# A change to a kernel

A Trainium2 kernel in raw Bass. Each change is traced through the code before it is run; then its result is given, and at the end why.

## The inputs

From the reference program:

~~~python
kernel_name = 'mk_macaron_d2_jaxref_r4_c2dba2'
~~~

The reference program's inputs, by name, type and shape:

~~~text
L0_attn_x: float32 [2, 2048, 256]
L0_attn_Wq: float32 [256, 256]
L0_attn_Wk: float32 [256, 256]
L0_attn_Wv: float32 [256, 256]
L0_attn_Wo: float32 [256, 256]
L0_attn_Wa: float32 [256, 16]
L0_attn_ba: float32 [16]
L0_attn_Wb: float32 [256, 16]
L0_attn_bb: float32 [16]
L0_attn_Wgd: float32 [256, 128]
L0_attn_Wgu: float32 [128, 256]
L0_attn_rms_w: float32 [16, 16]
L0_attn_qcw: float32 [256, 4]
L0_attn_qcb: float32 [256]
L0_attn_kcw: float32 [256, 4]
L0_attn_kcb: float32 [256]
L0_attn_vcw: float32 [256, 4]
L0_attn_vcb: float32 [256]
L0_ffn_gate_w: float32 [8, 256]
L0_ffn_gate_b: float32 [8]
L0_ffn_expert_w: float32 [8, 256, 256]
L0_ffn_expert_b: float32 [8, 256]
L1_attn_Wq: float32 [256, 256]
L1_attn_bq: float32 [256]
L1_attn_Wk: float32 [256, 256]
L1_attn_bk: float32 [256]
L1_attn_Wv: float32 [256, 256]
L1_attn_bv: float32 [256]
L1_attn_Wo: float32 [256, 256]
L1_attn_bo: float32 [256]
L1_attn_Whel: float32 [16, 64, 16]
L1_attn_bhel: float32 [16, 64]
L1_ffn_prototypes: float32 [32, 256]
L1_ffn_B: float32 [32, 16, 256]
L1_ffn_A: float32 [32, 256, 16]
L1_ffn_bias: float32 [32, 256]
L1_ffn_temp: float32 []
~~~

## The kernel

This version passes the check below. Parts that the changes do not touch are left out, as marked.

~~~python
import math
from contextlib import ExitStack
import concourse.bass as bass
from concourse import mybir
F32 = mybir.dt.float32
F16 = mybir.dt.float16
BF16 = mybir.dt.bfloat16
U32 = mybir.dt.uint32
ALU = mybir.AluOpType
ACT = mybir.ActivationFunctionType
AX = mybir.AxisListType
P = 128
# ... lines 13 to 15 left out
D = 256
CT = D // P
BLK = 512
# ... lines 19 to 23 left out
class Scope:
# ... lines 25 to 28 left out
    def __exit__(self, *error):
# ... lines 30 to 32 left out
        return self.stack.__exit__(*error)
    def sb(self, name, shape, dtype=F32):
        return self.stack.enter_context(self.nc.sbuf_tensor(f"{self.stage}_{name}", shape, dtype))
    def ps(self, name, shape, dtype=F32):
        return self.stack.enter_context(self.nc.psum_tensor(f"{self.stage}_{name}", shape, dtype))
    def sem(self, name):
        self.semaphores.append(self.nc.alloc_semaphore(f"{self.stage}_{name}"))
        return self.semaphores[-1]
def tokens(i, size=BLK):
    return bass.ds(i * size, size)
def over_tiles(ap, tiles):
    return ap.unsqueeze(1).broadcast_to([ap.shape[0], tiles, ap.shape[1]])
# ... lines 45 to 59 left out
def layer_norm(nc, c, stage, xn, sums, parts=None, x_loaded=None):
    x, mean_matrix = c["x"], c["mean_matrix"]
    SLOTS = 4
    with Scope(nc, stage) as s:
        mean = s.ps("mean", [P, 2, BLK])
        var = s.ps("var", [P, 2, BLK])
# ... lines 66 to 72 left out
        with nc.Block() as block:
# ... lines 74 to 93 left out
            def _(act):
                nc.scalar.preload_act_table_set(LOG_EXP_SET)
                for n in range(NBLK + 4):
# ... lines 97 to 109 left out
                    if n >= 4 and parts is not None:
                        m = n - 4
                        act.wait_ge(normed, (m + 1) * CT)
                        nc.scalar.activation(parts[:, 0, :, tokens(m)], xn[:, :, tokens(m)], ACT.Copy).then_inc(high_ready, 1)
# ... lines 114 to 142 left out
def gated_experts(nc, c, dram, stage, x_loaded=None):
    E = dram["gate_w"].shape[2]
    x = c["x"]
    with Scope(nc, stage) as s:
# ... lines 147 to 165 left out
        logit_sum = s.ps("logit_sum", [P, B * E])
        pre = s.ps("pre", [P, 4, BLK])
# ... lines 168 to 175 left out
        with nc.Block() as block:
            @block.sync
            def _(sp):
                for tile, table in ((gate_w, "gate_w"), (gate_b, "gate_b")):
                    sp.dma_start(tile[:], dram[table]).then_inc(tables_loaded, 16)
# ... lines 181 to 187 left out
            def _(pe):
# ... lines 189 to 193 left out
                pe.sem_inc(pre_ready, CREDIT)
# ... lines 195 to 208 left out
            def _(act):
# ... lines 210 to 213 left out
                act.sem_inc(hidden_ready, CREDIT)
                def high_weights(pair, slot):
                    act.wait_ge(expert_loaded[slot], (pair + 1) * 16)
                    act.wait_ge(pre_ready, (pair * 2 + slot + 1) * PER_EXPERT)
                    nc.scalar.activation(weights[:, slot, 0].rearrange("p t d -> p (t d)"), expert[:, slot, 0:CT * D], ACT.Copy).then_inc(high_ready, 1)
# ... lines 219 to 239 left out
            def _(dve):
                dve.wait_ge(tables_loaded, 32)
                nc.vector.tensor_reduce(pooled[:], sums[:].rearrange("p c (b n) -> p c b n", b=B), AX.X, ALU.add).then_inc(gate_step, 1)
# ... lines 243 to 248 left out
                nc.vector.scalar_tensor_tensor(logits[:], logit_sum[:].rearrange("p (b e) -> p b e", b=B), float(D) / T,
                                               over_tiles(gate_b[:], B), ALU.mult, ALU.add).then_inc(gate_step, 1)
# ... lines 251 to 261 left out
                nc.vector.tensor_reduce(total[:], chosen[:], AX.X, ALU.add).then_inc(gate_step, 1)
# ... lines 263 to 268 left out
                dve.sem_inc(added, SLOTS)
                with dve.Fori(0, E // 2) as pair:
                    for u in range(2):
                        for n in range(NBLK):
                            for o in range(CT):
# ... lines 274 to 277 left out
                                nc.vector.scalar_tensor_tensor(x[:, o, tokens(n)], hidden[:, k % SLOTS],
                                                               gate[:, b, bass.ds(pair * 2 + u, 1)], x[:, o, tokens(n)],
                                                               ALU.mult, ALU.add).then_inc(added, 1)
def prototype_mixture(nc, c, dram, stage, result=None):
# ... lines 282 to 287 left out
    with Scope(nc, stage) as s:
# ... lines 289 to 321 left out
        d2 = s.ps("d2", [P, 2, BLK])
        turned = s.ps("turned", [P, 2, BLK])
        low_sum = s.ps("low_sum", [P, 2, BLK])
        out = s.ps("out", [P, 2, BLK])
# ... lines 326 to 337 left out
        with nc.Block() as block:
            @block.sync
            def _(sp):
                for tile, table in ((proto, "proto"), (proto_rows, "proto_rows"), (temp, "temp"), (numbers, "numbers"), (down, "proto_B"),
                                    (up, "proto_A"), (bias, "proto_bias"), (spread, "proto_spread")):
                    sp.dma_start(tile[:], dram[table]).then_inc(loaded, 16)
# ... lines 344 to 420 left out
            def _(pool):
                for i, (table, parts) in enumerate(TABLES):
                    pool.wait_ge(tables_high, i + 1)
                    nc.gpsimd.tensor_tensor(parts[:, 1], table[:], parts[:, 0], ALU.subtract).then_inc(tables_rest, 1)
# ... lines 425 to 429 left out
            def _(act):
# ... lines 431 to 439 left out
                for table, parts in TABLES:
                    nc.scalar.activation(parts[:, 0], table[:], ACT.Copy).then_inc(tables_high, 1)
                nc.scalar.activation(spread_exact[:], spread[:], ACT.Copy).then_inc(tables_high, 1)
                act.wait_ge(route_step, 2 + 2 * TILES)
                nc.scalar.activation(ratio[:], gap[:], ACT.Exp).then_inc(ratio_ready, 1)
                for n in range(NBLK):
                    act.wait_ge(mix_turned_ready, n + 1)
                    nc.scalar.activation(mix_parts[:, 0, tokens(n)], mix_turned[0:NP, n % 2], ACT.Copy).then_inc(mix_high_ready, 1)
                act.sem_inc(wide_ready, AHEAD)
                with act.Fori(0, NBLK // 2) as pair:
                    for k in range(2 * RT):
# ... lines 451 to 453 left out
                        nc.scalar.activation(wide[:, k % 2], wide_sum[:, k % 2], ACT.Copy).then_inc(wide_ready, 1)
                        act.wait_ge(low_ready, count + 1 + AHEAD)
                        act.wait_ge(used, count + 1)
                        nc.scalar.activation(low_parts[:, 0, k % 4], low[:, k % 2], ACT.Copy).then_inc(low_high_ready, 1)
            @block.vector
            def _(dve):
# ... lines 460 to 471 left out
                for n in range(NBLK):
                    dve.wait_ge(d2_ready, n + 1)
                    nc.vector.tensor_scalar(dist[:, tokens(n)], d2[0:NP, n % 2], p2[:, 0:1], 0.0, ALU.add, ALU.max).then_inc(clamped_ready, 1)
# ... lines 475 to 488 left out
                nc.vector.tensor_scalar(share[:, 1], ratio[:], 1.0, None, ALU.add).then_inc(route_step, 1)
# ... lines 490 to 495 left out
                for rank in range(2):
                    nc.vector.tensor_tensor(picked[:, rank], numbers[:].unsqueeze(1).broadcast_to([P, TILES, NP]),
                                            whichf[:, :, rank:rank + 1].broadcast_to([P, TILES, NP]), ALU.is_equal).then_inc(route_step, 1)
                dve.wait_ge(route_step, done + 7)
                for rank in range(2):
                    nc.vector.tensor_tensor(picked[:, rank], picked[:, rank],
                                            share[:, rank].unsqueeze(2).broadcast_to([P, TILES, NP]), ALU.mult).then_inc(route_step, 1)
                dve.wait_ge(route_step, done + 9)
                nc.vector.tensor_tensor(picked[:, 0], picked[:, 0], picked[:, 1], ALU.add).then_inc(picked_ready, 1)
# ... lines 505 to 508 left out
                dve.sem_inc(low_ready, AHEAD)
                dve.sem_inc(used, CREDIT)
                dve.sem_inc(added, CT)
                dve.sem_inc(low_rest_ready, AHEAD)
                with dve.Fori(0, NBLK // 2) as pair:
                    for k in range(2 * RT + 1):
# ... lines 515 to 519 left out
                        if k > 0 and k % RT == 0:
                            n = pair * 2 + k // RT - 1
                            dve.wait_ge(used, (n + 1) * RT + CREDIT)
                            for o in range(CT):
                                nc.vector.tensor_tensor(x[:, o, tokens(n)], x[:, o, tokens(n)], out[:, o], ALU.add).then_inc(added, 1)
HEADS = 16
HD = D // HEADS
# ... lines 527 to 533 left out
MAX_ROW = HX + 3 * HD
V_SCALE = 16.0
PROB_SCALE = 256.0
ONES = 2 * HD
V_COLS = ONES + 1
def project_qkv(nc, c, dram, stage, xn, qk, v):
    with Scope(nc, stage) as s:
# ... lines 541 to 547 left out
        acc = s.ps("acc", [P, 4, BLK])
# ... lines 549 to 557 left out
        with nc.Block() as block:
            @block.sync
            def _(sp):
                for tile, table in ((w_qk, "att_w_qk"), (w_v, "att_w_v"), (b_qk, "att_b_qk"), (b_v, "att_b_v")):
                    sp.dma_start(tile[:], dram[table]).then_inc(loaded, 16)
                for r in range(len(steps) // HALF):
                    w, tile, n = steps[r * HALF]
                    rows = w * BH * HD + (n // HALF) * D + tile * P
# ... lines 566 to 596 left out
            def _(dve):
# ... lines 598 to 608 left out
                for i in range(N // P):
                    k = len(steps) + i
                    dve.wait_ge(acc_ready, k + 1)
                    nc.vector.tensor_tensor(v_sum[:, i % 2], acc[:, k % 4, 0:D], b_v[:], ALU.add).then_inc(v_ready, 1)
# ... lines 613 to 615 left out
                    nc.vector.tensor_scalar(columns[:, :, 0:HD], by_head, V_SCALE, None, ALU.mult).then_inc(v_step, 1)
                    dve.wait_ge(v_step, 2 * i + 1)
                    nc.vector.scalar_tensor_tensor(columns[:, :, HD:ONES], by_head, V_SCALE, columns[:, :, 0:HD],
                                                   ALU.mult, ALU.subtract).then_inc(v_step, 1)
                nc.vector.memset(v[:, :, :, ONES], V_SCALE)
def helical_features(nc, c, dram, stage, qk):
# ... lines 622 to 625 left out
    STEPS = T // BLK
# ... lines 627 to 629 left out
    with Scope(nc, stage) as s:
# ... lines 631 to 643 left out
        acc = s.ps("acc", [P, ACC, 2, BLK])
        more_squares = s.ps("more_squares", [P, 2, BLK])
# ... lines 646 to 654 left out
        def choose(row):
            at = slice(row, row + COMBOS)
            return chosen[at], c["identity"][at, at].unsqueeze(2).broadcast_to([COMBOS, COMBOS, BLK])
        with nc.Block() as block:
# ... lines 659 to 689 left out
            def _(act):
# ... lines 691 to 707 left out
                nc.scalar.activation(*choose(PART_ROWS[1]), ACT.Copy).then_inc(chosen_ready, 1)
# ... lines 709 to 714 left out
            def _(dve):
                def split_bias():
# ... lines 717 to 722 left out
                    for number, row in enumerate(PART_ROWS):
                        at = slice(row, row + COMBOS)
                        left = turned[at]
                        for part in range(number):
# ... lines 727 to 738 left out
                def square_sum(k):
# ... lines 740 to 742 left out
                    nc.vector.tensor_tensor(norm_sq[:, k % 2], more_squares[:, k % 2], squares[:, k % 2], ALU.add).then_inc(norm_ready, 1)
# ... lines 744 to 770 left out
def head_attention(nc, c, dram, stage, v):
    with Scope(nc, stage) as s:
# ... lines 773 to 784 left out
        scores = s.ps("scores", [P, 2, T // 2])
        peek = s.ps("peek", [P, 2, BLK])
        out = s.ps("out", [P, 2, BLK])
# ... lines 788 to 795 left out
        STEPS = 2 * QT
# ... lines 797 to 806 left out
        W_CREDIT, H_CREDIT, R_CREDIT, K_CREDIT, O_CREDIT = 2 * STEPS, 4, 4, 2, 2
# ... lines 808 to 815 left out
        with nc.Block() as block:
            @block.sync
            def _(sp):
                hel, dot = dram["att_hel"], dram["att_dot"]
                def load(quad, slot):
                    head = quad * SLOTS + slot
                    at_q, at_k = bass.ds(head * PAIRS, PAIRS), bass.ds(head * PAIRS + BH * PAIRS, PAIRS)
                    for parity in range(2):
                        rows = slice(parity * PAIRS, (parity + 1) * PAIRS)
                        more_rows = slice(HX + parity * PAIRS, HX + (parity + 1) * PAIRS)
                        for tile, rows_of, number, source in (
# ... lines 827 to 829 left out
                            sp.dma_start(tile[rows_of, slot, number], source).then_inc(loaded[slot], 16)
                    for part, (q_part, k_part) in enumerate(((0, 0), (0, 1), (1, 0))):
                        rows = slice(HX + part * HD, HX + (part + 1) * HD)
                        sp.dma_start(q[rows, slot, 0], dot[q_part, bass.ds(head * HD, HD)]).then_inc(loaded[slot], 16)
                        sp.dma_start(k[rows, slot, 0], dot[k_part, bass.ds(head * HD + BH * HD, HD)]).then_inc(loaded[slot], 16)
# ... lines 835 to 838 left out
                def store_out(quad, slot, half):
                    head = quad * SLOTS + slot
                    sp.wait_ge(out_copied, head * 2 + half + 1 + O_CREDIT)
                    for j in (1, 0):
                        queries = tokens(half * 2 + j)
                        for part in range(2):
                            sp.dma_start(dram["att_o"][part, bass.ds(head * HD, HD), queries], out_copy[j * WIDE + part * HD:j * WIDE + (part + 1) * HD, half]
# ... lines 846 to 867 left out
            def _(pool):
                for slot in range(SLOTS):
                    nc.gpsimd.memset(v_head[:, slot, :, V_COLS:], 0.0)
                pool.sem_inc(rest_b_ready, R_CREDIT)
# ... lines 872 to 881 left out
            def _(pe):
# ... lines 883 to 895 left out
                def score(quad, slot, step):
# ... lines 897 to 901 left out
                    for number, rows in ((1, P), (0, MAX_ROW + 1)):
                        for j in range(2):
                            mm = nc.tensor.matmul(scores[:, step % 2, tokens(j)], k[0:rows, slot, number, tile * P:(tile + 1) * P],
                                                  q[0:rows, slot, number, tokens(half * 2 + j)], start=number == 1, stop=number == 0)
# ... lines 906 to 932 left out
                pe.sem_inc(weighed, W_CREDIT)
# ... lines 934 to 944 left out
            def _(act):
# ... lines 946 to 953 left out
                def copy_out(head, half):
                    act.wait_ge(weighed, head * STEPS + (half + 1) * QT + W_CREDIT)
                    act.wait_ge(out_stored[half], head * 96 + 1)
                    nc.scalar.activation(out_copy[:, half], out[:, half], ACT.Copy).then_inc(out_copied, 1)
# ... lines 958 to 963 left out
                act.sem_inc(high_ready, H_CREDIT)
                act.sem_inc(out_copied, O_CREDIT)
# ... lines 966 to 971 left out
            def _(dve):
                def read_peeks(quad, slot, numbers):
                    head = quad * SLOTS + slot
                    for m in numbers:
# ... lines 976 to 978 left out
                        nc.vector.tensor_reduce(maxima[:, m:m + 1], peek[:, m % 2], AX.X, ALU.max).then_inc(peek_read, 1)
                def shifts(quad, slot):
                    head = quad * SLOTS + slot
                    dve.wait_ge(peek_read, (head + 1) * PEEKS + K_CREDIT)
                    nc.vector.tensor_reduce(tile_max[:], maxima[:].rearrange("p (t b) -> p t b", b=4), AX.X, ALU.max).then_inc(max_step, 1)
                def shift_rows(quad, slot, first=False):
# ... lines 985 to 989 left out
                    nc.vector.tensor_scalar(shift_row[:], out[0:QT, 0, 0:P], -LOGIT_SCALE, math.log(PROB_SCALE), ALU.mult, ALU.add
# ... lines 991 to 1010 left out
                dve.sem_inc(peek_read, K_CREDIT)
                dve.sem_inc(max_step, 1)
                dve.sem_inc(rest_a_ready, R_CREDIT)
                for half in range(2):
                    dve.sem_inc(out_stored[half], 1)
# ... lines 1016 to 1025 left out
def project_out(nc, c, dram, stage):
    x = c["x"]
    ROWS = P // BH
    with Scope(nc, stage) as s:
# ... lines 1030 to 1034 left out
        acc = s.ps("acc", [P, 2, CT, BLK])
# ... lines 1036 to 1038 left out
        with nc.Block() as block:
            @block.sync
            def _(sp):
# ... lines 1042 to 1045 left out
                for b in range(B):
                    for tile in range(CT):
                        first = b * HEADS + tile * HEADS // CT
                        sp.dma_start(inv[:, tile, b * T:(b + 1) * T],
                                     dram["att_inv"][first:first + HEADS // CT].unsqueeze(1).broadcast_to([HEADS // CT, HD, T])).then_inc(inv_loaded[b], 16)
# ... lines 1051 to 1072 left out
            def _(dve):
                def add(n):
                    for o in range(CT):
                        dve.wait_ge(acc_ready, n * CT + o + 1)
                        nc.vector.scalar_tensor_tensor(x[:, o, tokens(n)], acc[:, n % 2, o], b_o[:, o:o + 1], x[:, o, tokens(n)],
                                                       ALU.add, ALU.add).then_inc(added, 1)
# ... lines 1079 to 1081 left out
                for n in range(NBLK):
# ... lines 1083 to 1085 left out
                    nc.vector.tensor_tensor(parts[:, 0, :, tokens(n)], parts[:, 0, :, tokens(n)], parts[:, 1, :, tokens(n)], ALU.add).then_inc(whole, 1)
# ... lines 1087 to 1090 left out
                    if n >= 1:
                        add(n - 1)
                add(NBLK - 1)
def helical_attention(nc, c, dram, stage):
    dram["att_dot"] = nc.dram_tensor("att_dot", (2, 2 * BH * HD, T), F16, kind="Internal").ap()
    dram["att_hel"] = nc.dram_tensor("att_hel", (2, 2, 2 * BH * PAIRS, T), F16, kind="Internal").ap()
    dram["att_o"] = nc.dram_tensor("att_o", (2, BH * HD, T), F32, kind="Internal").ap()
# ... lines 1098 to 1113 left out
QUARTERS = 4
JQ = 16 // QUARTERS
SPAN = 64
CHUNK = 8
CHUNKS = SPAN // CHUNK
SOLVE, MIX = 0, CHUNK * CHUNK
K_IN = MIX + CHUNK * CHUNK
K_OUT = K_IN + CHUNK * HD
Q_IN = K_OUT + CHUNK * HD
DECAY = Q_IN + CHUNK * HD
RECORD = DECAY + 1
def delta_gates(nc, c, dram, stage, xn):
    with Scope(nc, stage) as s:
# ... lines 1127 to 1133 left out
        acc = s.ps("acc", [P, 2, BLK])
        acc_down = s.ps("acc_down", [P, 2, BLK])
        acc_up = s.ps("acc_up", [P, 2, CT, BLK])
        loaded, ab_sum, ab_ready, ab_clipped = s.sem("loaded"), s.sem("ab_sum"), s.sem("ab_ready"), s.sem("ab_clipped")
        down_sum, down_ready, up_sum, gate_ready, stored = s.sem("down_sum"), s.sem("down_ready"), s.sem("up_sum"), s.sem("gate_ready"), s.sem("stored")
        with nc.Block() as block:
            @block.sync
            def _(sp):
                for tile, table in ((w_ab, "delta_w_ab"), (b_ab, "delta_b_ab"), (w_down, "delta_w_down"), (w_up, "delta_w_up")):
                    sp.dma_start(tile[:], dram[table]).then_inc(loaded, 16)
# ... lines 1144 to 1193 left out
def delta_projections(nc, c, dram, stage, xn, qkv):
    with Scope(nc, stage) as s:
# ... lines 1196 to 1198 left out
        acc = s.ps("acc", [P, 4, BLK])
# ... lines 1200 to 1204 left out
        with nc.Block() as block:
# ... lines 1206 to 1222 left out
            def _(act):
# ... lines 1224 to 1230 left out
                for r in range(len(rounds)):
                    if r >= 2:
                        act.wait_ge(tap_done, (r - 1) * PER_ROUND)
                    for n in range(NBLK):
                        act.wait_ge(acc_ready, r * NBLK + n + 1)
                        at = TAPS - 1 + n % HALF * BLK
                        nc.scalar.activation(pre[:, r % 2, n // HALF, at:at + BLK], acc[:, (r * NBLK + n) % 4], ACT.Copy).then_inc(pre_ready, 1)
                        if n % HALF == HALF - 1:
# ... lines 1239 to 1241 left out
                            nc.scalar.activation(qkv[:, w, tile, b * T:(b + 1) * T], pre[:, r % 2, b, 0:T], ACT.Copy,
# ... lines 1243 to 1247 left out
            def _(dve):
                nc.vector.memset(pre[:, :, :, 0:TAPS - 1], 0.0).then_inc(zeroed, 1)
                for r, (w, tile) in enumerate(rounds):
                    for tap in range(1, TAPS):
                        for b in range(B):
# ... lines 1253 to 1257 left out
                            nc.vector.scalar_tensor_tensor(part, pre[:, r % 2, b, tap:tap + T], taps[:, w, tile, tap:tap + 1], part,
                                                           ALU.mult, ALU.add).then_inc(tap_done, 1)
def delta_normalise(nc, c, dram, stage, qkv):
    with Scope(nc, stage) as s:
# ... lines 1262 to 1264 left out
        sums = s.ps("sums", [P, 2, BLK])
# ... lines 1266 to 1316 left out
def delta_chunks(nc, c, dram, stage, number):
    PARTS = P // BH
    RUNS = T // SPAN // PARTS // 2
    N_CHUNKS = RUNS * CHUNKS
    C = CHUNK
    with Scope(nc, stage) as s:
        kq = s.sb("kq", [P, 2, RUNS, HD, SPAN])
# ... lines 1324 to 1327 left out
        terms = s.sb("terms", [P, 4, CHUNKS, C, HD])
        own_terms = s.sb("own_terms", [P, 2, CHUNKS, C, HD])
        solve_terms = s.sb("solve_terms", [P, N_CHUNKS, C - 1, C - 1])
        record = s.sb("record", [P, 2, CHUNKS, RECORD])
# ... lines 1332 to 1345 left out
        def multiply_row(engine, out, run, w, t):
            return engine.tensor_tensor(out[:, :, 0:t + w], by_token(0, run)[:, :, 0:t + w],
                                        by_token(w, run)[:, :, t].unsqueeze(2).broadcast_to([P, CHUNKS, t + w, HD]), ALU.mult)
        with nc.Block() as block:
            @block.sync
            def _(sp):
                for b in range(B):
                    for part in range(PARTS):
                        at = slice((b * PARTS + part) * HEADS, (b * PARTS + part + 1) * HEADS)
                        first = (part * 2 + number) * RUNS
                        for w, name in enumerate(("delta_k", "delta_q")):
                            sp.dma_start(kq[at, w].rearrange("p r i t -> p r (i t)"),
                                         dram[name][b, first:first + RUNS].rearrange("r (h i) t -> h r (i t)", i=HD)).then_inc(loaded, 16)
                            sp.dma_start(ab[at, w], dram["delta_ab"][b, w * HEADS:(w + 1) * HEADS, first * SPAN:(first + RUNS) * SPAN]).then_inc(loaded, 16)
                for run in range(RUNS):
# ... lines 1361 to 1363 left out
                    for b in range(B):
                        for part in range(PARTS):
                            at = slice((b * PARTS + part) * HEADS, (b * PARTS + part + 1) * HEADS)
                            sp.dma_start(dram["delta_record"][b, (part * 2 + number) * RUNS + run], record[at, run % 2].rearrange("p m e -> p (m e)")
                                         ).then_inc(stored[run % 2], 16)
                for slot in range(2):
                    sp.wait_ge(stored[slot], RUNS // 2 * B * PARTS * 16)
            @block.gpsimd
            def _(pool):
                pool.wait_ge(loaded, LOADED)
                for k, (run, w, t) in enumerate(pool_rows):
                    if k >= SLOTS:
                        pool.wait_ge(terms_read, k - SLOTS + 1)
                    multiply_row(nc.gpsimd, terms[:, k % SLOTS], run, w, t).then_inc(terms_ready, 1)
                pool.wait_ge(g_step, C + 1)
                for run in range(RUNS):
                    at = slice(run * CHUNKS, (run + 1) * CHUNKS)
                    if run >= 2:
                        pool.wait_ge(stored[run % 2], run // 2 * B * PARTS * 16)
                    for w, first, place in ((0, 0, K_IN), (1, 1, Q_IN)):
                        nc.gpsimd.tensor_tensor(record[:, run % 2, :, place:place + C * HD].rearrange("p m (t i) -> p m t i", i=HD), by_token(w, run),
                                                g[:, at, first:first + C, 0].unsqueeze(3).broadcast_to([P, CHUNKS, C, HD]), ALU.mult
                                                ).then_inc(pool_done, 1)
            @block.scalar
            def _(act):
                act.wait_ge(solve_step, SOLVED)
                for run in range(RUNS):
                    at = slice(run * CHUNKS, (run + 1) * CHUNKS)
                    if run >= 2:
                        act.wait_ge(stored[run % 2], run // 2 * B * PARTS * 16)
                    nc.scalar.activation(record[:, run % 2, :, SOLVE:SOLVE + C * C], solve[:, at].rearrange("p n t s -> p n (t s)"), ACT.Copy).then_inc(copied, 1)
                    nc.scalar.activation(record[:, run % 2, :, DECAY], g[:, at, C, 0], ACT.Copy).then_inc(copied, 1)
            @block.vector
            def _(dve):
                nc.vector.memset(g[:], 1.0).then_inc(g_step, 1)
                nc.vector.memset(gram[:], 0.0).then_inc(zeroed, 1)
                nc.vector.memset(solve[:], 0.0).then_inc(zeroed, 1)
                dve.wait_ge(loaded, LOADED)
                for t in range(C):
                    dve.wait_ge(g_step, t + 1)
                    nc.vector.tensor_tensor(g[:, :, t + 1, 0:t + 1], g[:, :, t, 0:t + 1], alpha[:, :, t].unsqueeze(2).broadcast_to([P, N_CHUNKS, t + 1]),
                                            ALU.mult).then_inc(g_step, 1)
                dve.wait_ge(zeroed, 2)
                def sum_row(out, run, w, t):
                    return nc.vector.tensor_reduce(gram[:, w, run * CHUNKS:(run + 1) * CHUNKS, t, 0:t + w], out[:, :, 0:t + w], AX.X, ALU.add)
                own = 0
                for k, row in enumerate(pool_rows):
                    dve.wait_ge(terms_ready, k + 1)
                    sum_row(terms[:, k % SLOTS], *row).then_inc(terms_read, 1)
                    if own < len(own_rows) and own * len(pool_rows) <= k * len(own_rows):
                        if own >= 2:
                            dve.wait_ge(own_read, own - 1)
                        multiply_row(nc.vector, own_terms[:, own % 2], *own_rows[own]).then_inc(own_ready, 1)
                        if own >= 1:
                            dve.wait_ge(own_ready, own)
                            sum_row(own_terms[:, (own - 1) % 2], *own_rows[own - 1]).then_inc(own_read, 1)
                        own += 1
                dve.wait_ge(own_ready, len(own_rows))
                sum_row(own_terms[:, (own - 1) % 2], *own_rows[-1]).then_inc(own_read, 1)
                dve.wait_ge(terms_read, len(pool_rows))
                dve.wait_ge(own_read, len(own_rows))
                dve.wait_ge(g_step, C + 1)
                low = gram[:, 0, :, 1:, 0:C - 1]
                nc.vector.tensor_tensor(low, low, g[:, :, 1:C, 1:C], ALU.mult).then_inc(solve_step, 1)
                nc.vector.tensor_scalar(solve[:].rearrange("p n t s -> p n (t s)")[:, :, 0:C * C:C + 1], beta, -1.0, None, ALU.mult).then_inc(solve_step, 1)
                dve.wait_ge(solve_step, 2)
                nc.vector.tensor_tensor(low, low, beta[:, :, 1:].unsqueeze(3).broadcast_to([P, N_CHUNKS, C - 1, C - 1]), ALU.mult).then_inc(solve_step, 1)
                for t in range(1, C):
                    dve.wait_ge(solve_step, 3 + 2 * (t - 1))
                    nc.vector.tensor_tensor(solve_terms[:, :, 0:t, 0:t], solve[:, :, 0:t, 0:t].rearrange("p n s c -> p n c s"),
                                            gram[:, 0, :, t, 0:t].unsqueeze(2).broadcast_to([P, N_CHUNKS, t, t]), ALU.mult).then_inc(solve_step, 1)
                    dve.wait_ge(solve_step, 3 + 2 * (t - 1) + 1)
                    nc.vector.tensor_reduce(solve[:, :, t, 0:t], solve_terms[:, :, 0:t, 0:t], AX.X, ALU.add, negate=True).then_inc(solve_step, 1)
                for run in range(RUNS):
                    at = slice(run * CHUNKS, (run + 1) * CHUNKS)
                    if run >= 2:
                        dve.wait_ge(stored[run % 2], run // 2 * B * PARTS * 16)
                    nc.vector.tensor_tensor(record[:, run % 2, :, MIX:MIX + C * C].rearrange("p m (t s) -> p m t s", s=C), gram[:, 1, at],
                                            g[:, at, 1:, 1:], ALU.mult).then_inc(dve_done, 1)
                    nc.vector.tensor_tensor(record[:, run % 2, :, K_OUT:K_OUT + C * HD].rearrange("p m (i s) -> p m i s", s=C),
                                            kq[:, 0, run].rearrange("p i (m u) -> p m i u", u=C),
                                            g[:, at, C, 1:].unsqueeze(2).broadcast_to([P, CHUNKS, HD, C]), ALU.mult).then_inc(dve_done, 1)
def delta_recurrence(nc, c, dram, stage):
    C = CHUNK
    LANES = 2
    JL = JQ // LANES
# ... lines 1450 to 1460 stand in the diff
        o_halves = s.sb("o_halves", [P, 2, JQ, C, FOLD])
        o_quarters = s.sb("o_quarters", [P, 2, JQ, C, FOLD // 2])
        o_out = s.sb("o_out", [P, 2, JQ, SPAN])
        loaded = [s.sem(f"loaded{slot}") for slot in range(2)]
# ... lines 1465 to 1470 stand in the diff
        STEP = 6
        BEFORE = STEP * CHUNKS * 2
        C0 = BEFORE + 1
        O_CREDIT = 2 * CHUNKS
        def wait_chains(queue, count):
            for lane in range(LANES):
                queue.wait_ge(chain[lane], count)
        with nc.Block() as block:
            @block.sync
            def _(sp):
                def load(pair, slot):
                    for b in range(B):
                        half = slice(b * P // B, (b + 1) * P // B)
                        chunk = bass.ds(pair * 2 + slot, 1)
                        sp.dma_start(record[half, slot].rearrange("p m e -> p (m e)"), dram["delta_record"][b, chunk].squeeze(0).unsqueeze(1)
                                     .broadcast_to([HEADS, QUARTERS, CHUNKS * RECORD])).then_inc(loaded[slot], 16)
                        sp.dma_start(vt[half, slot], dram["delta_v"][b, chunk].rearrange("r (p j) t -> (r p) (j t)", j=JQ)).then_inc(loaded[slot], 16)
                def store(pair, slot):
                    sp.wait_ge(o_ready, (pair * 2 + slot + 1) * CHUNKS + O_CREDIT)
                    for b in range(B):
                        half = slice(b * P // B, (b + 1) * P // B)
                        sp.dma_start(dram["delta_o"][b, bass.ds(pair * 2 + slot, 1)].rearrange("r (p j) t -> (r p) (j t)", j=JQ),
                                     o_out[half, slot]).then_inc(stored[slot], 16)
                for slot in range(2):
                    load(0, slot)
                with sp.Fori(1, ROUNDS // 2) as pair:
                    for slot in range(2):
                        store(pair - 1, slot)
                        load(pair, slot)
                for slot in range(2):
                    store(ROUNDS // 2 - 1, slot)
                for slot in range(2):
                    sp.wait_ge(stored[slot], ROUNDS // 2 * 32 + 32)
            @block.scalar
            def _(act):
                with act.Fori(0, ROUNDS // 2) as pair:
                    for slot in range(2):
                        act.wait_ge(loaded[slot], (pair + 1) * LOADS)
                        wait_chains(act, (pair * 2 + slot) * CHUNKS * STEP + 1)
                        for j in range(JQ):
                            ins = nc.scalar.activation(terms[:, slot, :, j, :, HD], vt[:, slot, j].rearrange("p (m t) -> p m t", t=C), ACT.Copy)
                        ins.then_inc(v_ready, 1)
                        for m in range(CHUNKS):
# ... lines 1514 to 1536 stand in the diff
                            pool.wait_ge(o_ready, number + O_CREDIT - 1)
                            nc.gpsimd.tensor_tensor(o_quarters[:, m % 2], o_halves[:, m % 2, :, :, 0:FOLD // 2], o_halves[:, m % 2, :, :, FOLD // 2:],
                                                    ALU.add).then_inc(o_quarters_ready, 1)
            @block.vector
            def _(dve):
                def outputs(pair, slot, m):
                    dve.wait_ge(o_quarters_ready, (pair * 2 + slot) * CHUNKS + m + 1)
                    if m == 0:
                        dve.wait_ge(stored[slot], pair * 32 + 32)
                    nc.vector.tensor_reduce(o_out[:, slot, :, m * C:(m + 1) * C], o_quarters[:, m % 2], AX.X, ALU.add).then_inc(o_ready, 1)
                def product(out, matrix, vector, rows, columns):
                    return nc.vector.tensor_tensor(out, matrix.rearrange("p (r c) -> p r c", c=columns).unsqueeze(1).broadcast_to([P, JL, rows, columns]),
                                                   vector.unsqueeze(2).broadcast_to([P, JL, rows, columns]), ALU.mult)
                def link(slot, m, number, at):
                    table = record[:, slot, m]
                    for lane in range(LANES):
                        js = slice(lane * JL, (lane + 1) * JL)
                        dve.wait_ge(chain[lane], number * STEP + C0 + at)
                        if at == 0:
                            ins = product(terms[:, slot, m, js, :, 0:HD], table[:, K_IN:K_IN + C * HD], state[:, (m - 1) % 4, js], C, HD)
                        elif at == 1:
                            ins = nc.vector.tensor_reduce(error[:, m % 2, js], terms[:, slot, m, js], AX.X, ALU.add)
                        elif at == 2:
                            ins = product(u_terms[:, m % 2, js], table[:, SOLVE:SOLVE + C * C], error[:, m % 2, js], C, C)
                        elif at == 3:
                            ins = nc.vector.tensor_reduce(u[:, m % 4, js], u_terms[:, m % 2, js], AX.X, ALU.add)
                        elif at == 4:
                            ins = product(s_terms[:, m % 2, js, :, 0:C], table[:, K_OUT:K_OUT + C * HD], u[:, m % 4, js], HD, C)
                        else:
                            ins = nc.vector.tensor_reduce(state[:, m % 4, js], s_terms[:, m % 2, js], AX.X, ALU.add)
                        ins.then_inc(chain[lane], 1)
                for lane in range(LANES):
                    dve.sem_inc(chain[lane], BEFORE)
                    dve.wait_ge(chain[lane], BEFORE)
                    nc.vector.memset(state[:, 3, lane * JL:(lane + 1) * JL], 0.0).then_inc(chain[lane], 1)
                dve.sem_inc(o_ready, O_CREDIT)
                for slot in range(2):
                    dve.sem_inc(stored[slot], 32)
                with dve.Fori(0, ROUNDS // 2) as pair:
                    for slot in range(2):
                        dve.wait_ge(v_ready, pair * 2 + slot + 1)
                        for m in range(CHUNKS):
                            number = (pair * 2 + slot) * CHUNKS + m
                            for at in range(STEP):
                                if at == 5:
                                    if m >= 1:
                                        outputs(pair, slot, m - 1)
                                    dve.wait_ge(decayed, number + 1)
                                link(slot, m, number, at)
                        outputs(pair, slot, CHUNKS - 1)
def delta_output(nc, c, dram, stage):
    x = c["x"]
    with Scope(nc, stage) as s:
        o_all = s.sb("o_all", [P, CT, N])
        gate = s.sb("gate", [P, CT, N])
        w_o = s.sb("w_o", [P, CT, D])
        rms_w = s.sb("rms_w", [P, CT])
        eps = s.sb("eps", [P, 1])
        squares = s.sb("squares", [P, 2, CT, BLK])
        log_sq = s.sb("log_sq", [P, 2, CT, BLK])
        inv = s.sb("inv", [P, 2, CT, BLK])
        sums = s.ps("sums", [P, 2, CT, BLK])
        acc = s.ps("acc", [P, 2, CT, BLK])
        tables_loaded, loaded = s.sem("tables_loaded"), [s.sem(f"loaded{b}") for b in range(B)]
        eps_ready, squares_ready, sums_ready, log_ready, inv_ready, step_done, acc_ready, added = (
            s.sem("eps_ready"), s.sem("squares_ready"), s.sem("sums_ready"), s.sem("log_ready"), s.sem("inv_ready"),
            s.sem("step_done"), s.sem("acc_ready"), s.sem("added"))
        with nc.Block() as block:
            @block.sync
            def _(sp):
                for tile, table in ((w_o, "delta_w_o"), (rms_w, "delta_rms_w")):
                    sp.dma_start(tile[:], dram[table]).then_inc(tables_loaded, 16)
                for b in range(B):
                    for tile in range(CT):
                        sp.dma_start(o_all[:, tile, b * T:(b + 1) * T].rearrange("p (r t) -> p r t", t=SPAN),
                                     dram["delta_o"][b, :, tile * P:(tile + 1) * P].rearrange("r p t -> p r t")).then_inc(loaded[b], 16)
                    sp.dma_start(gate[:, :, b * T:(b + 1) * T], dram["delta_gate"][:, :, b * T:(b + 1) * T]).then_inc(loaded[b], 16)
            @block.tensor
            def _(pe):
                pe.wait_ge(tables_loaded, 32)
                for n in range(NBLK + 1):
                    if n < NBLK:
                        pe.wait_ge(squares_ready, n + 1)
                        if n >= 2:
                            pe.wait_ge(log_ready, n - 1)
                        for tile in range(CT):
                            mm = nc.tensor.matmul(sums[:, n % 2, tile], c["head_sum"][:], squares[:, n % 2, tile], start=True, stop=True)
                        mm.then_inc(sums_ready, 1)
                    if n >= 1:
                        pe.wait_ge(step_done, n * 2 * CT)
                        if n >= 3:
                            pe.wait_ge(added, n - 2)
                        for o in range(CT):
                            for tile in range(CT):
                                mm = nc.tensor.matmul(acc[:, (n - 1) % 2, o], w_o[:, tile, o * P:(o + 1) * P], o_all[:, tile, tokens(n - 1)],
                                                      start=tile == 0, stop=tile == CT - 1)
                        mm.then_inc(acc_ready, 1)
            @block.scalar
            def _(act):
                def lengths(n):
                    act.wait_ge(sums_ready, n + 1)
                    nc.scalar.activation(log_sq[:, n % 2], sums[:, n % 2], ACT.Ln, bias=eps[:, 0:1], scale=1.0 / 16).then_inc(log_ready, 1)
                    act.wait_ge(log_ready, n + 1)
                    if n >= 2:
                        act.wait_ge(step_done, (n - 1) * 2 * CT)
                    nc.scalar.activation(inv[:, n % 2], log_sq[:, n % 2], ACT.Exp, scale=-0.5).then_inc(inv_ready, 1)
                nc.scalar.preload_act_table_set(LOG_EXP_SET)
                act.wait_ge(eps_ready, 1)
                for n in range(NBLK):
                    if n % (NBLK // B) == 0:
                        act.wait_ge(loaded[n // (NBLK // B)], 16 * (CT + 1))
# ... lines 1648 to 1654 left out
            def _(dve):
                nc.vector.memset(eps[:], RMS_EPS).then_inc(eps_ready, 1)
                dve.wait_ge(tables_loaded, 32)
                for n in range(NBLK + 1):
# ... lines 1659 to 1668 left out
                    if n >= 1:
                        dve.wait_ge(acc_ready, n)
                        nc.vector.tensor_tensor(x[:, :, tokens(n - 1)], x[:, :, tokens(n - 1)], acc[:, (n - 1) % 2], ALU.add).then_inc(added, 1)
def delta_attention(nc, c, dram, stage):
# ... lines 1673 to 1675 left out
    dram["delta_record"] = nc.dram_tensor("delta_record", (B, T // SPAN, HEADS, CHUNKS * RECORD), F32, kind="Internal").ap()
# ... lines 1677 to 1705 left out
def lay_out(inputs):
# ... lines 1707 to 1709 left out
    def helical_weights(w):
        out = np.zeros((8, HD, CT, 2, 2, QG, PAIRS), np.float32)
        for head in range(HEADS):
            tile, of_eight = divmod(head, 8)
            half, of_four = divmod(of_eight, QG)
            out[of_eight, :, tile, half, :, of_four] = w[head].reshape(PAIRS, 2, HD).transpose(2, 1, 0)
# ... lines 1716 to 1767 left out
~~~

## The check

Each version is built for the chip and then run in the instruction-level simulator with its race detector on. The run must end, and the outputs must be finite and agree with the reference within bounds. A version can fail by a data race, a semaphore race, a deadlock, NaN or inf, wrong values, a read of memory that it has not written, or a refusal by the build. The simulator fills memory that was never written with NaN and refuses most reads of bytes that still belong to an earlier tile. The race detector takes semaphore waits and drains, with what follows from them, as order. Queue order serves between TensorE's matmuls and transposes, except in the row-tile case below; on another engine it does not order a compute instruction's write after an earlier compute instruction's read, whatever the distance. It also counts as data races, when nothing orders them, two engines on one PSUM bank and 32-partition quadrant, reads included; two matmuls from different row tiles of one tiling mode into one bank and quadrant; and two Pool instructions in which different Q7 cores both read or both write the same 16 partitions, the cores being counted from each operand's start partition. A wait on an engine's compute instruction covers its earlier compute instructions. Most reads of SBUF or PSUM bytes last written under another tensor's name are refused, padding included.

## Change 1, to the kernel above

~~~diff
--- before.py
+++ after.py
@@ -1450,11 +1450,13 @@
     with Scope(nc, stage) as s:
         record = s.sb("record", [P, 2, CHUNKS, RECORD])
         vt = s.sb("vt", [P, 2, JQ, SPAN])
-        state = s.sb("state", [P, 4, JQ, HD])
+        state = s.ps("state", [P, 4, JQ, HD])
+        state_copy = s.sb("state_copy", [P, 4, JQ, HD])
         terms = s.sb("terms", [P, 2, CHUNKS, JQ, C, HD + 1])
-        error = s.sb("error", [P, 2, JQ, C])
+        error = s.ps("error", [P, 2, JQ, C])
         u_terms = s.sb("u_terms", [P, 2, JQ, C, C])
-        u = s.sb("u", [P, 4, JQ, C])
+        u = s.ps("u", [P, 4, JQ, C])
+        u_copy = s.sb("u_copy", [P, 4, JQ, C])
         s_terms = s.sb("s_terms", [P, 2, JQ, HD, C + 1])
         o_terms = s.sb("o_terms", [P, 2, JQ, C, HD + C])
         FOLD = (HD + C) // 2
@@ -1465,6 +1467,7 @@
         stored = [s.sem(f"stored{slot}") for slot in range(2)]
         o_halves_ready, o_quarters_ready = s.sem("o_halves_ready"), s.sem("o_quarters_ready")
         chain = [s.sem(f"chain{lane}") for lane in range(LANES)]
+        state_copied, u_copied = s.sem("state_copied"), s.sem("u_copied")
         v_ready, decayed, o_terms_ready, o_ready = s.sem("v_ready"), s.sem("decayed"), s.sem("o_terms_ready"), s.sem("o_ready")
         ROUNDS = T // SPAN
         LOADS = 3 * B * 16 - B * 16
@@ -1514,23 +1517,29 @@
                             wait_chains(act, ((pair * 2 + slot) * CHUNKS + m) * STEP + C0)
                             nc.scalar.activation(s_terms[:, m % 2, :, :, C], state[:, (m - 1) % 4], ACT.Copy,
                                                  scale=record[:, slot, m, DECAY:DECAY + 1]).then_inc(decayed, 1)
+                            number = (pair * 2 + slot) * CHUNKS + m
+                            act.wait_ge(o_terms_ready, number * 2 + O_CREDIT - 6)
+                            nc.scalar.activation(state_copy[:, (m - 1) % 4], state[:, (m - 1) % 4], ACT.Copy).then_inc(state_copied, 1)
+                            wait_chains(act, number * STEP + C0 + 4)
+                            nc.scalar.activation(u_copy[:, m % 4], u[:, m % 4], ACT.Copy).then_inc(u_copied, 1)
             @block.gpsimd
             def _(pool):
+                pool.sem_inc(o_terms_ready, O_CREDIT)
                 with pool.Fori(0, ROUNDS // 2) as pair:
                     for slot in range(2):
                         pool.wait_ge(loaded[slot], (pair + 1) * LOADS)
                         for m in range(CHUNKS):
                             number = (pair * 2 + slot) * CHUNKS + m
                             table = record[:, slot, m]
-                            wait_chains(pool, number * STEP + C0)
-                            nc.gpsimd.tensor_tensor(o_terms[:, m % 2, :, :, 0:HD], state[:, (m - 1) % 4].unsqueeze(2).broadcast_to([P, JQ, C, HD]),
+                            pool.wait_ge(state_copied, number + 1)
+                            nc.gpsimd.tensor_tensor(o_terms[:, m % 2, :, :, 0:HD], state_copy[:, (m - 1) % 4].unsqueeze(2).broadcast_to([P, JQ, C, HD]),
                                                     table[:, Q_IN:Q_IN + C * HD].rearrange("p (t i) -> p t i", i=HD).unsqueeze(1)
                                                     .broadcast_to([P, JQ, C, HD]), ALU.mult).then_inc(o_terms_ready, 1)
-                            wait_chains(pool, number * STEP + C0 + 4)
-                            nc.gpsimd.tensor_tensor(o_terms[:, m % 2, :, :, HD:], u[:, m % 4].unsqueeze(2).broadcast_to([P, JQ, C, C]),
+                            pool.wait_ge(u_copied, number + 1)
+                            nc.gpsimd.tensor_tensor(o_terms[:, m % 2, :, :, HD:], u_copy[:, m % 4].unsqueeze(2).broadcast_to([P, JQ, C, C]),
                                                     table[:, MIX:MIX + C * C].rearrange("p (t s) -> p t s", s=C).unsqueeze(1)
                                                     .broadcast_to([P, JQ, C, C]), ALU.mult).then_inc(o_terms_ready, 1)
-                            pool.wait_ge(o_terms_ready, number * 2 + 2)
+                            pool.wait_ge(o_terms_ready, number * 2 + 2 + O_CREDIT)
                             nc.gpsimd.tensor_tensor(o_halves[:, m % 2], o_terms[:, m % 2, :, :, 0:FOLD], o_terms[:, m % 2, :, :, FOLD:], ALU.add
                                                     ).then_inc(o_halves_ready, 1)
                             pool.wait_ge(o_halves_ready, number + 1)
~~~

### Trace

1. The hunks, in order.
 - Hunk 1: `state`, `error` and `u` move from SBUF to PSUM (`s.ps`), with shapes [128,4,4,16], [128,2,4,8] and [128,4,4,8] in F32. `state_copy` and `u_copy` are new SBUF tensors.
 - Hunk 2: semaphores `state_copied` and `u_copied` are added.
 - Hunk 3, scalar: after the decay, a wait on `o_terms_ready`, a copy `state` → `state_copy`, a wait on the chains at +4, and a copy `u` → `u_copy`.
 - Hunk 3, Pool: `o_terms_ready` gets a start of `O_CREDIT`. Pool reads the copies and waits on the two new semaphores. Its own wait on `o_terms_ready` is raised by `O_CREDIT`.

2. Sizes. `JQ` = 16 // 4 = 4 and `HD` = 256 // 16 = 16. `state` takes 4·4·16·4 = 1024 bytes per partition, `error` 2·4·8·4 = 256, and `u` 4·4·8·4 = 512. The sum is 1792 bytes, so three banks suffice even with one bank per tensor. No other PSUM tensor appears in this scope's printed lines. SBUF grows by the two copies and shrinks by the three moved tensors, for no net growth worth a sum.

3. Are the operands legal?
 - The `at == 0` product reads `table` (SBUF) and `state` (PSUM). `at == 2` reads `table` and `error`; `at == 4` reads `table` and `u`. Each has one PSUM input, and the Trainium skill's PSUM page allows one to a VectorE instruction.
 - The reductions at 1, 3 and 5 read SBUF and write F32 to PSUM, a 4-byte dtype. The memset of `state[:, 3, ...]` is F32 as well.
 - Pool's inputs are now `state_copy`, `u_copy`, `table`, `o_terms` and `o_halves`, all SBUF, so GpSimd never touches PSUM.
 - ScalarE may read PSUM, and its outputs are in SBUF. No refusal follows from these operands.

4. Are the new bytes written before they are read? For number 0 (m = 0), the scalar queue reads `state` slot (0-1)%4 = 3, which the memsets wrote. It writes `state_copy` slot 3, and Pool waits `state_copied` ≥ 1 and reads slot 3. `u` slot 0 is written at `at == 3`, which brings each chain to C0 + 4. The scalar queue waits for exactly that and then writes `u_copy` slot 0, and Pool waits `u_copied` ≥ 1. The writer is known for every read.

5. Can the copies be overwritten too early? `O_CREDIT` = 16.
 - The scalar wait is number·2 + 10. At number 0 it is 10, which the starting 16 meets. At number 3 it is 16, also met.
 - At number 4 it is 18, so both products of number 0 are done. `state_copy` slot 3 and `u_copy` slot 0 are reused there, and their readers were number 0's products.
 - In a middle trip, number 12, the wait is 34 = 16 + 18, so the products of numbers 0 to 8 are done. Slots 3 and 0 were last read by number 8.
 - In the last chunk of any slot, m = 7, `state_copy` slot 6%4 = 2 was last read by number - 4, which the same formula covers. This is closed by `act.wait_ge(o_terms_ready, number * 2 + O_CREDIT - 6)`.

6. Can Pool's wait be met wrongly? After number's two products the count is 16 + 2·(number+1), exactly `number * 2 + 2 + O_CREDIT`. Only Pool's queue raises it in the printed lines, and the credit comes first in its program. The new scalar wait is met only by those same increments in order.

7. Is there a cycle? The scalar queue at number waits for u at `at == 3` of the same number. The vector queue reaches `at == 3` without `decayed`, needing only the chains and, at a slot's start, `v_ready`. `v_ready` for the next slot comes after the scalar queue's m = 7 copies, which need only the vector's `at == 3` of m = 7. `decayed` is incremented before the new waits of its own number. Vector `outputs(m-1)` needs Pool at m-1, which needs `u_copied` for m-1, and that needs chain work already done. No cycle appears.

8. Can the PSUM slots be rewritten under the scalar's copy reads? The vector at number writes `state` slot m%4 at `at == 5`, after `outputs(m - 1)` for m ≥ 1. That output required Pool's `o_quarters` for m-1, which follows `u_copied` for m-1 and so also the `state` copy. The old reader of slot m%4 was number - 3. `u` slot m%4 is last copied by number - 4, also behind. Same-byte write-after-read is ordered.

9. The remaining question is the bank, not the bytes. All of `state` spans 1024 bytes, and all 128 partitions are used by both engines. Take number 0.
 - `dve.sem_inc(chain[lane], BEFORE)` gives 6·8·2 = 96 and each memset adds 1, so each chain reaches 97 = `C0`.
 - The scalar queue waits `wait_chains(act, ... + C0)` for 97 on both chains, then reads `state[:, (m - 1) % 4]`, slot 3.
 - The vector queue at lane 0, `at == 0` waits for the same 97, then reads `state[:, (m - 1) % 4, js]`, slot 3 as well.
 Does any line put one before the other? The vector's first wait on the scalar queue after the slot's start is `dve.wait_ge(decayed, number + 1)`, just before `at == 5`. `v_ready` precedes the decay activation. The scalar's wait at 97 needs nothing from `at == 0`. The two reads are therefore unordered.

10. Reads beside reads were harmless in SBUF. In PSUM, the Trainium skill's PSUM page says two engines on one bank and quadrant collide, reads against reads included, and the check counts that as a data race. Both accesses take the very same words of slot 3, so they share a bank wherever the allocator puts `state`.

11. The same holds on later trips. At number 5 the scalar waits 5·6 + 97 = 127 and reads slot 0, while the vector's `at == 0` also starts at 127 on slot 0. The last chunk behaves alike. The added `state` copy has no wait for the vector's `at == 0` read either. The added `u` copy waits C0 + 4 and reads `u[:, m % 4]`, while the vector's `at == 4` reads the same slot after the same count, with no order between them. If `error` or `u` shares the bank of `state`, more pairs collide, but the finding does not need them.

12. Weighing: operands, space, copy slots, counts and progress all hold. The unordered PSUM reads by ScalarE and VectorE are present from the first chunk on every schedule, since no wait separates them. The forecast is a data race reported as a PSUM bank conflict on `state`, between the scalar's decay or copy read and the vector's first product.

Verdict before the run: it fails with a data race (chance of passing: 3 in 100).

### Result

The version failed with a data race.

~~~text
PsumBankConflict: PSUM bank conflict (core 0): DVE READ(delta_scan_state) and the earlier Activation READ(delta_scan_state) both use PSUM bank 0, partitions 0-31, and nothing orders them: the earlier instruction is Activation instruction #416 and engine DVE is only synchronized with Activation instructions through #414.
Prior Instruction I-3644 : ACT Activation wait:S[delta_scan_o_terms_ready]>=R[Activation_tmp_3641] out=[dt.float32@delta_scan_state_copy_set+192:[[256, 128], [1, 64]]] in=[dt.float32@delta_scan_state_set+192:[[256, 128], [1, 64]], 0, 1, 0] func=ActivationFunctionType.Copy  update:S[delta_scan_state_copied]++1
Current Instruction I-4287 : DVE TensorTensor wait:S[delta_scan_chain0]>=R[DVE_tmp_4284] out=[dt.float32@delta_scan_terms_set:[[8704, 128], [17, 16], [1, 16]]] in=[dt.float32@delta_scan_record_set+128:[[8208, 128], [0, 2], [1, 128]], dt.float32@delta_scan_state_set+192:[[256, 128], [16, 2], [0, 8], [1, 16]]] op=AluOpType.mult  update:S[delta_scan_chain0]++1
~~~

## Trying a fix

Steps 9 to 11 found this fault. Activation I-3644 (#416) is step 11's `state` copy, and DVE I-4287 is lane 0's `at == 0` product; `delta_scan_state_set+192` is slot 3. DVE knows Activation only through #414. Step 11's `u` pair needs an order too.

~~~diff
--- before.py
+++ after.py
@@ -1588,4 +1588,8 @@
                             number = (pair * 2 + slot) * CHUNKS + m
                             for at in range(STEP):
+                                if at == 0:
+                                    dve.wait_ge(state_copied, number + 1)
+                                elif at == 4:
+                                    dve.wait_ge(u_copied, number + 1)
                                 if at == 5:
                                     if m >= 1:
~~~

ScalarE reads `state` only between both lanes' `at == 5` and `at == 0`, and `u` only between `at == 3` and `at == 4`. That holds even if all three tensors share a bank, and the `state_copied` wait covers the earlier decay. The risk is a cycle: the `state` copy needs Pool only through `number - 4`, and the `u` copy only chain counts already reached. No semaphore or space is added, so a pass is likely. Chance of passing: 90 in 100.

The patched version passed the check.

The run confirms that with the two waits in place the reported reads are ordered and that the build and progress survive; by the code it is the `state_copied` wait that orders them; the patched version was not run on a chip. It does not test either wait alone, and no message ever named the `u` pair.

The patch cures the fault and keeps the three tensors in PSUM. It gives up the overlap of the scalar reads with `at == 0` and `at == 4`. The `state` copy's wait for Pool's products of `number - 4` adds no further order for `at == 0`: the vector queue has by then waited in `outputs` on `o_quarters_ready` for `number - 2`, which Pool raises after those products.

## Why change 1 failed

The deciding rule is in the Trainium skill's PSUM page and in the check: two engines on one bank and quadrant conflict, reads included. In the passing kernel the decay and the `at == 0` product had the same missing order, but `state` was in SBUF, where these two reads, by ScalarE and VectorE, need none.

A chip would be harmed where the accesses overlap: the page reports `PSUM_COLLISION` and mostly wrong data for colliding readers, ScalarE with VectorE reads included. Not run on a chip.

The trace in hindsight. The forecast was right. Steps 9 and 10 decided it, by the shared count 97 on both queues and the read-read rule.

Step 11's second pair, the `u` copy beside `at == 4`, was not reported; the patched version orders it with the wait on `u_copied`. Whether `error` or `u` shares the bank of `state` stays open, since the message names only `state`; the patched version does not depend on it.

The credits of steps 5 and 6 remain in the patched version. Step 7's progress argument had to be extended, because the vector queue now also waits for the scalar copies of its own number; the run came to its end with those waits. Step 7 was also wrong that the scalar queue's m = 7 copies need only the vector's `at == 3`: the `state` copy also waits on `o_terms_ready` for Pool's products through `number - 4`. That closes no cycle, since those products need copies and outputs of earlier numbers, and loads that the scalar queue has itself waited for.

To carry over. When a tensor moves from SBUF to PSUM, check that every pair of accesses by two engines to one bank and quadrant is ordered, reads against reads and accesses to different tensors too, and look for two queues released by the same semaphore count.
